# A change to a kernel

A Trainium2 kernel in raw Bass. Each change is traced through the code before it is run; then its result is given, and at the end why.

## The inputs

The reference program's inputs, by name, type and shape:

~~~text
L0_attn_hidden_states: float32 [4, 512, 128]
L0_attn_Wq: float32 [128, 128]
L0_attn_bq: float32 [128]
L0_attn_Wk: float32 [128, 128]
L0_attn_bk: float32 [128]
L0_attn_Wv: float32 [128, 128]
L0_attn_bv: float32 [128]
L0_attn_Wo: float32 [128, 128]
L0_attn_bo: float32 [128]
L0_attn_Weq: float32 [128, 128]
L0_attn_beq: float32 [128]
L0_attn_Wek: float32 [128, 128]
L0_attn_bek: float32 [128]
L0_attn_amp_w: float32 [16, 128]
L0_attn_amp_b: float32 [16]
L0_attn_ph_w: float32 [16, 128]
L0_attn_ph_b: float32 [16]
L0_attn_mix_w: float32 [16, 8, 8]
L0_attn_mix_b: float32 [16, 8]
L0_attn_ln_g: float32 [128]
L0_attn_ln_b: float32 [128]
L0_ffn_kernel: bfloat16 [128, 128]
L0_ffn_input_scale: float32 [1]
L0_ffn_kernel_scale: float32 [1]
L0_ffn_bias: bfloat16 [128]
~~~

## The kernel

This version passes the check below. Parts that the changes do not touch are left out, as marked.

~~~python
import concourse.bass as bass
from concourse import mybir
from contextlib import ExitStack
import math
fp32 = mybir.dt.float32
bf16 = mybir.dt.bfloat16
u32 = mybir.dt.uint32
ALU = mybir.AluOpType
ACT = mybir.ActivationFunctionType
B, S, D, H = 4, 512, 128, 16
HD = D // H
P = 128
NT = S // P
GH = 4
NG = H // GH
CH = 8
R = 2 * HD
TERMS = 6
KR = TERMS * R
MP = 3
SUP, DECAY, ENT, EPS = 0.3, 0.1, 0.5, 1e-5
SCALE = 1.0 / math.sqrt(HD)
NEG = -3.0e38
GROUPS = ((0, 3), (3 * R, 2), (5 * R, 1))
def attention_block(nc, hs, hsT, wqk, bqk, fac_q, fac_k, wv, wv_nat, mixbd, bv_col, mixb, wap, bap,
# ... lines 26 to 28 left out
    with ctx:
        def sb(name, shape, dt=fp32):
            return ctx.enter_context(nc.sbuf_tensor(name, shape, dt))
        def pb(name):
            return ctx.enter_context(nc.psum_tensor(name, [P, 512], fp32))
        def sem(name):
            return ctx.enter_context(nc.semaphore(name))
        hsT_sb = sb("hsT_sb", [P, B * S])
        hs_sb = sb("hs_sb", [P, B * NT, D])
# ... lines 38 to 44 left out
        bo_sb = sb("bo_sb", [P, D])
        g_sb = sb("g_sb", [P, D])
        b_sb = sb("b_sb", [P, D])
# ... lines 48 to 51 left out
        ss_sb = sb("ss_sb", [P, 1])
        fb_sb = sb("fb_sb", [P, D], bf16)
        id_sb = sb("id_sb", [P, P])
        idb_sb = sb("idb_sb", [P, P], bf16)
        fix_sb = sb("fix_sb", [P, P])
        km_sb = sb("km_sb", [P, 2])
# ... lines 58 to 63 left out
        Kst = sb("Kst", [P, NG, 2, GH, S], bf16)
        Kd = sb("Kd", [P, 2, 2, S], bf16)
# ... lines 66 to 72 left out
        PT = sb("PT", [P, 2, GH, S])
        V = sb("V", [P, B * NT, H, HD])
        Vst = sb("Vst", [P, 2, NT, GH, 32])
        CT = sb("CT", [P, NG, S])
        by_tile = lambda x: x[:, 0:NT * S].rearrange("p (t n) -> p t n", t=NT)
        on_diagonal = lambda x: x[:, :].rearrange("p (t n) -> p t n", t=NT)[:, :, 0:P]
        fixed, fixed_diag = by_tile(fixed_all), on_diagonal(fixed_all)
# ... lines 80 to 88 left out
        def lent(n):
            at[0] += n
            return early[:, at[0] - n:at[0]]
# ... lines 92 to 96 left out
        VS = [x.rearrange("p (i n) -> p i n", n=2 * D) for x in
              (Qst[:, NG - 1, :, :, :].rearrange("p f j n -> p (f j n)").bitcast(fp32),
               Rm[:, 1, :, :, :].rearrange("p j t n -> p (j t n)"))]
        HALF = B * NT // 2
        rden = sb("rden", [P, NT, H])
        x1 = sb("x1", [P, NT, D])
        x2 = sb("x2", [P, NT, D])
        st = sb("st", [P, NT, 6])
        mv = sb("mv", [P, NT, 2])
        ve = sb("ve", [P, NT])
        rstd = sb("rstd", [P, NT])
        q1 = sb("q1", [P, NT, D])
        q2 = sb("q2", [P, NT, D])
        cn = q1
        cnT = q2[:, :, :].rearrange("p t n -> p (t n)")
        xb = sb("xb", [P, NT, D], bf16)
        xq = sb("xq", [P, NT, D], bf16)
        xqT = sb("xqT", [P, S], bf16)
        SB = [pb(f"SB{i}") for i in range(3)]
        EB = pb("EB")
        ST = [pb("ST0"), pb("ST1")]
        CB = pb("CB")
        MB = pb("MB")
        VP = [CB, SB[2]]
        MBh = MB[:, :].bitcast(bf16)
        in_first = sem("in_first")
        in_rest = sem("in_rest")
        in_late = sem("in_late")
# ... lines 125 to 137 left out
        stacks_in = [sem(f"stacks_in{i}") for i in range(NG)]
        kd_ready = sem("kd_ready")
        e_ready = sem("e_ready")
        fixed_ready = sem("fixed_ready")
        s_ready = sem("s_ready")
# ... lines 143 to 152 left out
        ct_copied = sem("ct_copied")
        vp_ready = sem("vp_ready")
        vp_copied = sem("vp_copied")
        vprep = sem("vprep")
        vact = sem("vact")
        v_mixed = sem("v_mixed")
        c_pe = sem("c_pe")
        c_dve = sem("c_dve")
        c_pool = sem("c_pool")
        c_act = sem("c_act")
        k_dve = sem("k_dve")
        out_done = sem("out_done")
        passed = sem("passed")
        PE_C, DVE_C, POOL_C, ACT_C = 8, 59, 9, 2
        LAG = 6
        MAXIMA_AT = (0, 2)
        CONTEXT_AT = [(3, 0), (3, 2), (4, 0), (5, 3)]
        NORMED_AT, OUTPUT_AT, QUANTIZED_AT, FFN_AT = (6, 2), (7, 1), (13, 3), (14, 1)
        def piece(b, k):
            return 4 * b + (k - 1)
        def hold(eng, s, value):
            if isinstance(value, int):
                if value > 0:
                    eng.wait_ge(s, value)
            else:
                eng.wait_ge(s, value)
        def hold_apart(eng, s, value):
            hold(eng, s, value)
            if not isinstance(value, int):
                eng.sem_inc(passed, 1)
        block = ctx.enter_context(nc.Block())
        NFIRST, NREST, NLATE = 5, 12, 10
        LOADS = 8
        @block.sync
        def _(sp):
            def take(s, dst, src):
                sp.dma_start(dst, src).then_inc(s, 16)
# ... lines 190 to 207 left out
            def take_late():
                take(in_late, kern_sb[:, :], kern)
                take(in_late, sc_sb[:, 0:1], s_in.partition_broadcast(P))
                take(in_late, sc_sb[:, 1:2], s_k.partition_broadcast(P))
                for h_ in range(2):
                    take(in_late, hs_sb[:, h_ * 8:h_ * 8 + 8, :], hs.rearrange("(i p) d -> p i d", p=P)[:, h_ * 8:h_ * 8 + 8, :])
                take(in_late, wo_sb[:, :], wo)
                take(in_late, bo_sb[:, :], bo.partition_broadcast(P))
                take(in_late, g_sb[:, :], ln_g.partition_broadcast(P))
                take(in_late, b_sb[:, :], ln_b.partition_broadcast(P))
                take(in_late, fb_sb[:, :], fbias.partition_broadcast(P))
            def store(what, b, k, s):
                sp.dma_start(scratch[b, k % 2, k // 2].rearrange("f p r h n -> (r h) (f p) n"),
                             what.rearrange("p f a n -> p (f a) n")).then_inc(s, 16)
            def store_parts(b, k):
                hold_apart(sp, parts_ready, piece(b, k))
                store(parts[:, :, :, :], b, k, parts_stored)
# ... lines 225 to 260 left out
            def write_out(b):
                hold_apart(sp, c_dve, DVE_C * b + DVE_C)
                sp.dma_start(out[b].rearrange("(t p) d -> p t d", p=P), x1[:, :, :]).then_inc(out_done, 16)
            def body(b, first=False, last=False):
                for c in range(NG):
                    if not last:
                        store_parts(b + 1, c)
                    if not last or c == 0:
                        load_stacks(b, c + 3)
                if not first:
                    write_out(b - 1)
# ... lines 272 to 278 left out
        def _(pe):
            mm = nc.tensor.matmul
            def project(b, k, wait_sem, wait_value, bank=MB, done=proj_ready):
                hold(pe, wait_sem, wait_value)
                mm(bank[:, :], wqk_sb[:, k, :], hsT_sb[:, bass.ds(b * S, S)] if not isinstance(b, int)
                   else hsT_sb[:, b * S:b * S + S], start=True, stop=True).then_inc(done, 1)
            def entangled(b, c, j):
                g = c % NG
                if j == 0:
                    hold(pe, stacks_in[g], (LOADS * 16) * b + (LOADS * 16) * (1 + c // NG))
                hold(pe, kd_ready, 32 * b + (8 * c + 2 * j + 2))
                hold(pe, fixed_ready, 16 * b + (4 * c + j))
                for t in range(NT):
                    tile = slice(t * P, t * P + P)
                    e = mm(EB[:, tile], Qst[0:KR, g, 0, j, tile], Kd[0:KR, j % 2, 1, tile], start=True, stop=True)
                e.then_inc(e_ready, 1)
            def scores(b, c, j, t):
                g = c % NG
                tile = slice(t * P, t * P + P)
                i = 4 * j + t
                hold(pe, r_ready, 64 * b + (16 * c + (i - 2 if i else 0)))
                bank = SB[i % 3]
                s = mm(bank[:, tile], Qst[0:KR, g, 0, j, tile], Kd[0:KR, j % 2, 0, tile], start=True, stop=True)
                if t > 0:
                    s = mm(bank[:, 0:t * P], Qst[0:KR, g, 0, j, tile], Kst[0:KR, g, 0, j, 0:t * P],
                           start=True, stop=True)
                if t < NT - 1:
                    s = mm(bank[:, (t + 1) * P:S], Qst[0:KR, g, 1, j, tile],
                           Kst[0:KR, g, 1, j, (t + 1) * P:S], start=True, stop=True)
                s.then_inc(s_ready, 1)
            KM = KR + MP
            def scores_t(b, c, t, j):
                g = c % NG
                if t == 0 and j == 0:
                    hold(pe, mrows_in, 128 * b + 32 * (c + 1))
                    if isinstance(b, int) and b == c == 0:
                        pe.wait_ge(ones_set, 16 * (NG - 1))
                        pe.wait_ge(const_set, 5)
                    hold(pe, rm_ready, 16 * b + 4 * (c + 1))
                tile = slice(t * P, t * P + P)
                hold(pe, exp_ready, 64 * b + (16 * c + 4 * t + j - 1))
                bank = ST[j % 2]
                s = mm(bank[:, tile], Rm[:, c % 2, j, t, :], id_sb[:, :], start=True, stop=True, is_transpose=True)
                if t < NT - 1:
                    s = mm(bank[:, (t + 1) * P:S], Kst[0:KM, g, 0, j, tile], Qst[0:KM, g, 0, j, (t + 1) * P:S],
                           start=True, stop=True)
                if t > 0:
                    s = mm(bank[:, 0:t * P], Kst[0:KM, g, 1, j, tile], Qst[0:KM, g, 1, j, 0:t * P],
                           start=True, stop=True)
                s.then_inc(st_ready, 1)
            def contexts(b, c, t):
                if t == 0:
                    hold(pe, v_ready, 4 * b + (c + 1))
                    hold(pe, ct_copied, 4 * b + c)
                hold(pe, exp_ready, 64 * b + (16 * c + 4 * t + 4))
                for j in range(GH):
                    m = mm(CB[32 * j:32 * j + 32, :], Vst[:, c % 2, t, j, :], PT[:, t % 2, j, :],
                           start=(t == 0), stop=(t == NT - 1))
                m.then_inc(pv_ready, 1)
            def maxima_t(b, c, first):
                hold(pe, msplit, 16 * b + 4 * (c + 1))
                if first and c == 0:
                    hold(pe, early_split, 1)
                if not first and c in (1, 2):
                    hold(pe, c_dve, DVE_C * (b - 1) + (6, 9)[c - 1])
                mm(MBh[:, 0:P], mparts[:, :], idb_sb[:, :],
                   start=True, stop=True, is_transpose=True).then_inc(mt_ready, 1)
            def ending(b, slot, i):
                n = lambda x: PE_C * b + x
                after_dve = lambda x: hold(pe, c_dve, DVE_C * b + x)
                if (slot, i) in CONTEXT_AT:
                    t = CONTEXT_AT.index((slot, i))
                    if t == 0:
                        hold(pe, ct_copied, 4 * b + 4)
                    if t > 0:
                        after_dve(2 * t)
                    for g in range(NG):
                        m = mm(MB[:, g * P:g * P + P], CT[:, g, t * P:t * P + P], id_sb[:, :],
                               start=True, stop=True, is_transpose=True)
                    m.then_inc(c_pe, 1)
                if (slot, i) == NORMED_AT:
                    after_dve(8)
                    for t in range(NT):
                        m = mm(MB[:, t * P:t * P + P], cn[:, t, :], id_sb[:, :], start=True, stop=True, is_transpose=True)
                    m.then_inc(c_pe, 1)
                if (slot, i) == OUTPUT_AT:
                    hold(pe, c_act, ACT_C * b + 1)
                    for t in range(NT):
                        m = mm(MB[:, t * P:t * P + P], cnT[:, t * P:t * P + P], wo_sb[:, :], start=True, stop=True)
                    m.then_inc(c_pe, 1)
                if (slot, i) == QUANTIZED_AT:
                    after_dve(44)
                    for t in range(NT):
                        m = mm(MBh[:, t * P:t * P + P], xq[:, t, :], idb_sb[:, :], start=True, stop=True, is_transpose=True)
                    m.then_inc(c_pe, 1)
                if (slot, i) == (15, 3):
                    after_dve(45)
                if (slot, i) == FFN_AT:
                    hold(pe, c_act, ACT_C * b + 2)
                    for t in range(NT):
                        m = mm(MB[:, t * P:t * P + P], xqT[:, t * P:t * P + P], kq_sb[:, :], start=True, stop=True)
                    m.then_inc(c_pe, 1)
            pe.wait_ge(in_first, 16 * NFIRST)
            for k in range(4):
# ... lines 383 to 409 left out
            def step(b, c, t, first, last):
                for i in range(NT):
                    if not (last and c == NG - 1):
                        scores(b, c + 1, t, i)
                    n_ = 4 * (c + 1) + t + 1
                    if i == 3 and not (last and n_ >= H):
                        entangled(b, n_ // 4, n_ % 4)
                    k = 4 * t + i - LAG
                    if not (first and c == 0 and k < 0):
                        scores_t(b, c - (k < 0), k % 16 // 4, k % 4)
                    if i == 0 and not (first and c == 0 and t < 3):
                        contexts(b, c - (t < 3), (t - 3) % NT)
                    if (t, i) == MAXIMA_AT:
                        maxima_t(b, c, first)
                    if (t, i) == (1, 0) and not last:
                        project(b + 1, c, mt_copied, 4 * b + (c + 1))
                    if (t, i) == (1, 3) and not last:
                        hold(pe, proj_copied, piece(b + 1, c))
                    if not first:
                        ending(b - 1, 4 * c + t, i)
            def body(b, first=False, last=False):
                for c in range(NG):
                    for t in range(NT):
                        step(b, c, t, first, last)
# ... lines 434 to 440 left out
                scores_t(B - 1, NG - 1, k // 4, k % 4)
            contexts(B - 1, NG - 1, 2)
            contexts(B - 1, NG - 1, 3)
            for slot in range(16):
                for i in range(4):
                    ending(B - 1, slot, i)
        @block.scalar
        def _(act):
            def copy_proj(b, k, bank=MB):
                hold(act, proj_ready, piece(b, k))
                hold(act, faced_ready, piece(b, k) - 1)
                nc.scalar.activation(proj[:, :], bank[:, :], ACT.Identity, bias=bqk_sb[:, k:k + 1])\
                    .then_inc(proj_copied, 1)
            def cast_hi(b, k):
                hold(act, faced_ready, piece(b, k))
                hold(act, parts_stored, 64 * b + 16 * (k - 2))
                nc.scalar.activation(parts[:, :, 0, :], faced[:, :, :], ACT.Copy).then_inc(hi_ready, 1)
            def cast_mid(b, k):
                hold(act, left_ready, piece(b, k))
                nc.scalar.activation(parts[:, :, 1, :], faced[:, :, :], ACT.Copy).then_inc(mid_ready, 1)
            def place_maxima(b, c):
                hold(act, mt_copied, 4 * b + (c + 1))
                for f in range(2):
                    act.dma_start(Qst[KR:KR + MP, c, f, :, :].rearrange("p j n -> p (j n)"), mrows[:, :])\
                        .then_inc(mrows_in, 16)
            def exps(b, c, t, j):
                if j == 0:
                    hold(act, pv_ready, 16 * b + (4 * c + t - 1))
                hold(act, st_ready, 64 * b + (16 * c + 4 * t + j + 1))
                nc.scalar.activation(PT[:, t % 2, j, :], ST[j % 2][:, :], ACT.Exp).then_inc(exp_ready, 1)
            def copy_contexts(b, c):
                hold(act, pv_ready, 16 * b + 4 * (c + 1))
                if c == 0:
                    hold(act, c_pe, PE_C * b - 4)
                nc.scalar.activation(CT[:, c % NG, :], CB[:, :], ACT.Copy).then_inc(ct_copied, 1)
            def ending(b, slot):
                if slot == 7:
                    hold(act, c_pe, PE_C * b + 5)
                    nc.scalar.activation(cnT[:, :], MB[:, :], ACT.Copy).then_inc(c_act, 1)
                if slot == 14:
                    hold(act, c_pe, PE_C * b + 7)
                    nc.scalar.activation(xqT[:, :], MBh[:, 0:S], ACT.Copy).then_inc(c_act, 1)
            act.wait_ge(in_first, 16 * NFIRST)
            copy_proj(0, 2, SB[0])
            cast_hi(0, 2)
            copy_proj(0, 3, SB[1])
            cast_mid(0, 2)
            cast_hi(0, 3)
            cast_mid(0, 3)
            act.wait_ge(vprep, 4)
            co = lambda i: co_sb[:, i, :].rearrange("p (i h) -> p i h", h=H)
            nc.scalar.activation(co(0), ap_sb[:, :, 0:H], ACT.Exp, scale=-1.0).then_inc(vact, 1)
            nc.scalar.activation(co(1), ap_sb[:, :, H:2 * H], ACT.Tanh).then_inc(vact, 1)
            act.wait_ge(vact, 2)
            nc.scalar.activation(co_sb[:, 2, :], co_sb[:, 1, :], ACT.Sin, scale=math.pi).then_inc(vact, 1)
            act.wait_ge(const_set, 2)
            act.wait_ge(vprep, 5)
            nc.scalar.activation(co_sb[:, 3, :], co_sb[:, 3, :], ACT.Sin, scale=-math.pi, bias=halfpi[:, :])\
                .then_inc(vact, 1)
            def body(b, first=False, last=False):
                for c in range(NG):
                    for t in range(NT):
                        if not first:
                            ending(b - 1, 4 * c + t)
                        for j in range(GH):
                            k = 4 * t + j - LAG
                            if not (first and c == 0 and k < 0):
                                exps(b, c - (k < 0), k % 16 // 4, k % 4)
                            if (t, j) == (2, 1) and not (first and c == 0):
                                copy_contexts(b, c - 1)
                            if (t, j) == (0, 2):
                                place_maxima(b, c)
                            if not last and (t, j) == (1, 0):
                                copy_proj(b + 1, c)
                            if not last and (t, j) == (2, 0):
                                cast_hi(b + 1, c)
                            if not last and (t, j) == (3, 0):
                                cast_mid(b + 1, c)
# ... lines 519 to 528 left out
        def _(pool):
# ... lines 530 to 538 left out
            def split(b, k, step):
              if step == 0:
                hold(pool, proj_copied, piece(b, k))
                hold(pool, parts_ready, piece(b, k) - 1)
                both = proj[:, :].unsqueeze(1).broadcast_to([P, 2, S])
                nc.gpsimd.tensor_tensor(faced[:, :, :], both, fac_sb[k % 2][:, :, :], ALU.mult)\
                    .then_inc(faced_ready, 1)
              if step == 1:
                hold(pool, hi_ready, piece(b, k))
                nc.gpsimd.tensor_tensor(faced[:, :, :], faced[:, :, :], parts[:, :, 0, :], ALU.subtract)\
                    .then_inc(left_ready, 1)
              if step == 2:
                hold(pool, mid_ready, piece(b, k))
                nc.gpsimd.tensor_tensor(parts[:, :, 2, :], faced[:, :, :], parts[:, :, 1, :], ALU.subtract)\
                    .then_inc(parts_ready, 1)
            def less_maxima(b, c, j):
                g = c % NG
                hold(pool, r_ready, 16 * (4 * b) + (16 * c + 4 * j + 4))
                hold(pool, st_ready, 16 * (4 * b) + 16 * (c - 1))
                m = mx[:, g % 2, NT * j:NT * j + NT].unsqueeze(2).broadcast_to([P, NT, P])
                nc.gpsimd.tensor_tensor(Rm[:, g % 2, j, :, :], scored_diag[j % 2], m, ALU.subtract).then_inc(rm_ready, 1)
            def place_values(b, c):
                hold_apart(pool, pv_ready, 16 * b + 4 * (c - 1))
                if isinstance(b, int):
                    src = V[:, b * NT:b * NT + NT, c * GH:c * GH + GH, :]
                else:
                    src = V[:, bass.ds(b * NT, NT), c * GH:c * GH + GH, :]
                pool.tensor_copy(Vst[:, c % 2, :, :, 0:HD], src).then_inc(v_ready, 1)
            def ending(b, slot):
                def reciprocal_root(before, n):
                    hold_apart(pool, c_dve, DVE_C * b + before)
                    pool.tensor_scalar(ve[:, :], mv[:, :, 1], EPS, None, ALU.add).then_inc(c_pool, 1)
                    hold(pool, c_pool, POOL_C * b + n)
                    nc.gpsimd.tensor_tensor(rstd[:, :], ve[:, :], neghalf[:, :], ALU.pow).then_inc(c_pool, 1)
                rows = lambda x: x[:, :].unsqueeze(1).broadcast_to([P, NT, D])
                if slot == 8:
                    reciprocal_root(18, 1)
                if slot == 10:
                    hold(pool, c_dve, DVE_C * b + 22)
                    nc.gpsimd.tensor_tensor(x1[:, :, :], x1[:, :, :], rows(g_sb), ALU.mult).then_inc(c_pool, 1)
                    hold(pool, c_pool, POOL_C * b + 3)
                    nc.gpsimd.tensor_tensor(x1[:, :, :], x1[:, :, :], rows(b_sb), ALU.add).then_inc(c_pool, 1)
                    hold_apart(pool, c_pool, POOL_C * b + 4)
                    h_ = hs_sb[:, b * NT:b * NT + NT, :] if isinstance(b, int) else hs_sb[:, bass.ds(b * NT, NT), :]
                    nc.gpsimd.tensor_tensor(x1[:, :, :], x1[:, :, :], h_, ALU.add).then_inc(c_pool, 1)
                if slot == 11:
                    reciprocal_root(30, 6)
                if slot == 15:
                    reciprocal_root(55, 8)
            for k in (2, 3):
                for step in range(3):
                    split(0, k, step)
# ... lines 591 to 615 left out
            def body(b, first=False, last=False):
                for c in range(NG):
                    for j in range(GH):
                        if not first:
                            ending(b - 1, 4 * c + j)
                        if j == 0:
                            place_values(b, c)
                            if not last:
                                split(b + 1, c, 0)
                        if not (last and c == NG - 1):
                            less_maxima(b, c + 1, j)
                        if j in (1, 2) and not last:
                            split(b + 1, c, j)
# ... lines 629 to 635 left out
        def _(dve):
# ... lines 637 to 642 left out
            def early(ins):
                n_early[0] += 1
                ins.then_inc(early_split, 1)
                dve.wait_ge(early_split, n_early[0])
# ... lines 647 to 671 left out
            def link(ins):
                chain[0] += 1
                ins.then_inc(vprep, 1)
                dve.wait_ge(vprep, chain[0])
# ... lines 676 to 685 left out
            def klink(ins):
                kk[0] += 1
                ins.then_inc(k_dve, 1)
                dve.wait_ge(k_dve, kk[0])
            klink(v.tensor_copy(idb_sb[:, :], id_sb[:, :]))
            def quantize(dst, src, a, t1, t2, scale, step, part=(0, 9), n=None, base=0, settle=None):
                if n is not None and part[0] > 0:
                    n[0] = base + part[0]
                    settle()
                bits = lambda x: x.bitcast(u32)
                for k in range(*part):
                    if k == 0:
                        step(v.tensor_scalar(a, src, scale, None, ALU.mult))
                    if k == 1:
                        step(v.tensor_scalar(bits(t1), bits(a), 0x7F800000, None, ALU.bitwise_and))
                    if k == 2:
                        step(v.tensor_scalar(t1, t1, 2.0 ** -6, 1.5 * 2.0 ** 20, ALU.max, ALU.mult))
                    if k == 3:
                        step(v.tensor_tensor(a, a, t1, ALU.add))
                    if k == 4:
                        step(v.tensor_tensor(a, a, t1, ALU.subtract))
                    if k == 5:
                        step(v.tensor_tensor(t1, a, a, ALU.mult))
                    if k == 6:
                        step(v.tensor_scalar(t1, t1, 448.0 ** 2, 3e38, ALU.is_gt, ALU.mult))
                    if k == 7:
                        step(v.tensor_scalar(t1, t1, 3e38, 0.0, ALU.mult, ALU.mult))
                    if k == 8:
                        step(v.tensor_tensor(dst, a, t1, ALU.add))
            QUANTIZE_AT = ((0, 2), (2, 5), (5, 7), (7, 9))
            def quantize_kernel():
                dve.wait_ge(in_late, 16 * NLATE)
                klink(v.reciprocal(rs_sb[:, :], sc_sb[:, :]))
                klink(v.tensor_tensor(ss_sb[:, :], sc_sb[:, 0:1], sc_sb[:, 1:2], ALU.mult))
                quantize(kq_sb[:, :], kern_sb[:, :], q1[:, 0, :], q2[:, 0, :], None, rs_sb[:, 1:2], klink)
            def k_stacks(b, c, j):
                g = c % NG
                if j == 0:
                    hold(dve, stacks_in[g], (LOADS * 16) * b + (LOADS * 16) * (1 + c // NG))
                hold(dve, s_ready, 64 * b + (16 * c + 4 * j - 4))
                for s in range(2):
                    v.tensor_scalar(Kd[0:KR, j % 2, s, :], Kst[0:KR, g, 0, j, :], km_sb[0:KR, s:s + 1], None, ALU.mult)\
                        .then_inc(kd_ready, 1)
            def fix_diagonal(b, c, j):
                hold(dve, e_ready, 16 * b + (4 * c + j + 1))
                hold(dve, r_ready, 64 * b + (16 * c + 4 * j))
                v.tensor_tensor(fixed_diag, EB[:, :].rearrange("p (t n) -> p t n", t=NT), bc(fix_sb), ALU.mult)\
                    .then_inc(fixed_ready, 1)
            def complete(b, c, j, t):
                g = c % NG
                hold_apart(dve, s_ready, 64 * b + (16 * c + 4 * j + t + 1))
                if t == 0:
                    hold_apart(dve, fixed_ready, 16 * b + (4 * c + j + 1))
                    hold_apart(dve, rm_ready, 16 * b + (4 * c + j - 1))
                v.tensor_tensor_reduce(out=scored[j % 2][:, t, :], in0=SB[(4 * j + t) % 3][:, :], in1=fixed[:, t, :], scale=1.0,
                                       scalar=NEG, op0=ALU.add, op1=ALU.max,
                                       accum_out=mx[:, g % 2, NT * j + t:NT * j + t + 1]).then_inc(r_ready, 1)
# ... lines 743 to 756 left out
            def copy_maxima(b, c):
                hold(dve, mt_ready, 4 * b + (c + 1))
                hold(dve, mrows_in, 128 * b + 32 * c)
                v.tensor_copy(mrows[:, :], MBh[0:MP * GH * NT, 0:P]).then_inc(mt_copied, 1)
            def ending(b, slot, i):
                n = [0]
                done = lambda x: DVE_C * b + x
                def step(ins, chained=True):
                    n[0] += 1
                    ins.then_inc(c_dve, 1)
                    if chained:
                        settle()
                def settle():
                    hold_apart(dve, c_dve, done(n[0]))
                def stats(x, at):
                    n[0] = at
                    settle()
                    for t in range(NT):
                        step(v.bn_stats(st[:, t, :], x[:, t, :]), False)
                def aggregate(at):
                    n[0] = at
                    settle()
                    for t in range(NT):
                        step(v.bn_aggr(mv[:, t, :], st[:, t, :]), False)
                def normalize(dst, x, at, ready):
                    n[0] = at
                    settle()
                    hold_apart(dve, c_pool, POOL_C * b + ready)
                    for t in range(NT):
                        step(v.tensor_scalar(dst[:, t, :], x[:, t, :], mv[:, t, 0:1], rstd[:, t:t + 1],
                                             ALU.subtract, ALU.mult), False)
                product = MB[:, :].rearrange("p (t n) -> p t n", t=NT)
                here = (slot, i)
                if here in ((3, 1), (3, 3), (4, 0), (6, 0)):
                    t = ((3, 1), (3, 3), (4, 0), (6, 0)).index(here)
                    hold(dve, c_pe, PE_C * b + t + 1)
                    parts_ = MB[:, :].rearrange("p (h n) -> p h n", n=32)
                    n[0] = 2 * t
                    v.reciprocal(rden[:, t, :], parts_[:, :, HD]).then_inc(c_dve, 1)
                    n[0] += 1
                    hold(dve, c_dve, done(n[0]))
                    step(v.tensor_tensor(cn[:, t, :].rearrange("p (h d) -> p h d", d=HD), parts_[:, :, 0:HD],
                                         rden[:, t, :].unsqueeze(2).broadcast_to([P, H, HD]), ALU.mult), False)
                if here == (7, 3):
                    hold(dve, c_pe, PE_C * b + 6)
                    hold(dve, out_done, 16 * b + 16)
                    n[0] = 8
                    step(v.tensor_tensor(x1[:, :, :], product, bc(bo_sb), ALU.add))
                    h_ = hs_sb[:, b * NT:b * NT + NT, :] if isinstance(b, int) else hs_sb[:, bass.ds(b * NT, NT), :]
                    step(v.tensor_tensor(x1[:, :, :], x1[:, :, :], h_, ALU.add), False)
                if here == (8, 1):
                    stats(x1, 10)
                if here == (8, 2):
                    aggregate(14)
                if here == (9, 1):
                    normalize(x1, x1, 18, 2)
                if here == (11, 0):
                    hold_apart(dve, c_pool, POOL_C * b + 5)
                    stats(x1, 22)
                if here == (11, 1):
                    aggregate(26)
                if here == (11, 3):
                    normalize(x2, x1, 30, 7)
                if slot == 12:
                    if i == 0:
                        n[0] = 34
                        settle()
                        step(v.tensor_copy(xb[:, :, :], x2[:, :, :]))
                    quantize(xq[:, :, :], xb[:, :, :], q1[:, :, :], q2[:, :, :], None, rs_sb[:, 0:1], step,
                             QUANTIZE_AT[i], n, 35, settle)
                if here == (14, 3):
                    hold(dve, c_pe, PE_C * b + PE_C)
                    n[0] = 44
                    step(v.tensor_scalar(xb[:, :, :], product, ss_sb[:, 0:1], None, ALU.mult))
                    step(v.tensor_tensor(xb[:, :, :], xb[:, :, :], bc(fb_sb), ALU.add))
                    step(v.tensor_tensor(x2[:, :, :], x2[:, :, :], xb[:, :, :], ALU.add), False)
                if here == (15, 0):
                    stats(x2, 47)
                if here == (15, 1):
                    aggregate(51)
                if here == (15, 3):
                    normalize(x1, x2, 55, 9)
            k_stacks(0, 0, 0)
            for j in range(GH):
                fix_diagonal(0, 0, j)
# ... lines 842 to 846 left out
            def body(b, first=False, last=False):
                for c in range(NG):
                    more = not (last and c == NG - 1)
                    for j in range(GH):
                        n_ = 4 * (c + 1) + j + 1
                        if more:
                            fix_diagonal(b, c + 1, j)
                        for t in range(NT):
                            if more:
                                complete(b, c + 1, j, t)
                            if j == 0 and t == 1:
                                copy_maxima(b, c)
                            if t == 1 and not (last and n_ >= H):
                                k_stacks(b, n_ // 4, n_ % 4)
                            if not first:
                                ending(b - 1, 4 * c + j, t)
                    if more:
                        split_maxima(b, c + 1)
                    if first and c == 0:
                        quantize_kernel()
            body(0, first=True)
            with dve.Fori(1, B - 1) as b:
                body(b)
            body(B - 1, last=True)
            for slot in range(16):
                for i in range(4):
                    ending(B - 1, slot, i)
def _constants(np):
# ... lines 875 to 887 left out
def kernel(**inputs):
# ... lines 889 to 895 left out
    def chunked(x, kind):
        return x.reshape(H // CH, CH, HD, *x.shape[1:]).swapaxes(1, 2)
    def rows(plain, entangled):
        x = np.concatenate([chunked(plain, 0), chunked(entangled, 1)], axis=1)
        return x.reshape(H // CH, P, *x.shape[3:])
# ... lines 901 to 918 left out
    args = {n.removeprefix("in_"): nc.dram_tensor(n, x.shape, mybir.dt.from_np(x.dtype), kind="ExternalInput").ap()
            for n, x in arrays.items()}
    scratch = nc.dram_tensor("stacks", (B, 2, H // CH, 2, 3, R, CH, S), bf16, kind="Internal").ap()
    out = nc.dram_tensor("out", (B, S, D), fp32, kind="ExternalOutput").ap()
# ... lines 923 to 926 left out
~~~

## The check

Each version is built for the chip and then run in the instruction-level simulator with its race detector on. The run must end, and the outputs must be finite and agree with the reference within bounds. A version can fail by a data race, a semaphore race, a deadlock, NaN or inf, wrong values, a read of memory that it has not written, or a refusal by the build. The simulator fills memory that was never written with NaN and refuses most reads of bytes that still belong to an earlier tile.

## Change 1, to the kernel above

~~~diff
--- before.py
+++ after.py
@@ -73,7 +73,7 @@
         PT = sb("PT", [P, 2, GH, S])
         V = sb("V", [P, B * NT, H, HD])
         Vst = sb("Vst", [P, 2, NT, GH, 32])
-        CT = sb("CT", [P, NG, S])
+        CT = sb("CT", [P, 2, S])
         by_tile = lambda x: x[:, 0:NT * S].rearrange("p (t n) -> p t n", t=NT)
         on_diagonal = lambda x: x[:, :].rearrange("p (t n) -> p t n", t=NT)[:, :, 0:P]
         fixed, fixed_diag = by_tile(fixed_all), on_diagonal(fixed_all)
@@ -98,7 +98,10 @@
               (Qst[:, NG - 1, :, :, :].rearrange("p f j n -> p (f j n)").bitcast(fp32),
                Rm[:, 1, :, :, :].rearrange("p j t n -> p (j t n)"))]
         HALF = B * NT // 2
-        rden = sb("rden", [P, NT, H])
+        rden = sb("rden", [P, NT, GH])
+        cn = sb("cn", [P, NT, D])
+        hs_bo = sb("hs_bo", [P, NT, D])
+        hs_b = sb("hs_b", [P, NT, D])
         x1 = sb("x1", [P, NT, D])
         x2 = sb("x2", [P, NT, D])
         st = sb("st", [P, NT, 6])
@@ -107,7 +110,6 @@
         rstd = sb("rstd", [P, NT])
         q1 = sb("q1", [P, NT, D])
         q2 = sb("q2", [P, NT, D])
-        cn = q1
         cnT = q2[:, :, :].rearrange("p t n -> p (t n)")
         xb = sb("xb", [P, NT, D], bf16)
         xq = sb("xq", [P, NT, D], bf16)
@@ -156,6 +158,9 @@
         vprep = sem("vprep")
         vact = sem("vact")
         v_mixed = sem("v_mixed")
+        ctx_turned = sem("ctx_turned")
+        ctx_normed = sem("ctx_normed")
+        kd_too = sem("kd_too")
         c_pe = sem("c_pe")
         c_dve = sem("c_dve")
         c_pool = sem("c_pool")
@@ -163,11 +168,10 @@
         k_dve = sem("k_dve")
         out_done = sem("out_done")
         passed = sem("passed")
-        PE_C, DVE_C, POOL_C, ACT_C = 8, 59, 9, 2
+        PE_C, DVE_C, POOL_C, ACT_C = 4, 50, 10, 2
         LAG = 6
         MAXIMA_AT = (0, 2)
-        CONTEXT_AT = [(3, 0), (3, 2), (4, 0), (5, 3)]
-        NORMED_AT, OUTPUT_AT, QUANTIZED_AT, FFN_AT = (6, 2), (7, 1), (13, 3), (14, 1)
+        NORMED_AT, OUTPUT_AT, QUANTIZED_AT, FFN_AT = (3, 2), (6, 1), (13, 3), (14, 1)
         def piece(b, k):
             return 4 * b + (k - 1)
         def hold(eng, s, value):
@@ -286,7 +290,7 @@
                 g = c % NG
                 if j == 0:
                     hold(pe, stacks_in[g], (LOADS * 16) * b + (LOADS * 16) * (1 + c // NG))
-                hold(pe, kd_ready, 32 * b + (8 * c + 2 * j + 2))
+                hold(pe, kd_ready, 16 * b + (4 * c + j + 1))
                 hold(pe, fixed_ready, 16 * b + (4 * c + j))
                 for t in range(NT):
                     tile = slice(t * P, t * P + P)
@@ -298,6 +302,8 @@
                 i = 4 * j + t
                 hold(pe, r_ready, 64 * b + (16 * c + (i - 2 if i else 0)))
                 bank = SB[i % 3]
+                if t == 0:
+                    hold(pe, kd_too, 16 * b + (4 * c + j + 1))
                 s = mm(bank[:, tile], Qst[0:KR, g, 0, j, tile], Kd[0:KR, j % 2, 0, tile], start=True, stop=True)
                 if t > 0:
                     s = mm(bank[:, 0:t * P], Qst[0:KR, g, 0, j, tile], Kst[0:KR, g, 0, j, 0:t * P],
@@ -339,25 +345,22 @@
                 hold(pe, msplit, 16 * b + 4 * (c + 1))
                 if first and c == 0:
                     hold(pe, early_split, 1)
-                if not first and c in (1, 2):
-                    hold(pe, c_dve, DVE_C * (b - 1) + (6, 9)[c - 1])
+                if not first and c == 1:
+                    hold(pe, c_act, ACT_C * (b - 1) + 1)
                 mm(MBh[:, 0:P], mparts[:, :], idb_sb[:, :],
                    start=True, stop=True, is_transpose=True).then_inc(mt_ready, 1)
+            def turn_contexts(b, c, last_product):
+                hold(pe, ct_copied, 4 * b + (c + 1))
+                hold(pe, c_dve, last_product)
+                for t in range(NT):
+                    m = mm(MB[:, t * P:t * P + P], CT[:, c % 2, t * P:t * P + P], id_sb[:, :],
+                           start=True, stop=True, is_transpose=True)
+                m.then_inc(ctx_turned, 1)
             def ending(b, slot, i):
                 n = lambda x: PE_C * b + x
                 after_dve = lambda x: hold(pe, c_dve, DVE_C * b + x)
-                if (slot, i) in CONTEXT_AT:
-                    t = CONTEXT_AT.index((slot, i))
-                    if t == 0:
-                        hold(pe, ct_copied, 4 * b + 4)
-                    if t > 0:
-                        after_dve(2 * t)
-                    for g in range(NG):
-                        m = mm(MB[:, g * P:g * P + P], CT[:, g, t * P:t * P + P], id_sb[:, :],
-                               start=True, stop=True, is_transpose=True)
-                    m.then_inc(c_pe, 1)
                 if (slot, i) == NORMED_AT:
-                    after_dve(8)
+                    hold(pe, ctx_normed, 8 * b + 8)
                     for t in range(NT):
                         m = mm(MB[:, t * P:t * P + P], cn[:, t, :], id_sb[:, :], start=True, stop=True, is_transpose=True)
                     m.then_inc(c_pe, 1)
@@ -367,12 +370,10 @@
                         m = mm(MB[:, t * P:t * P + P], cnT[:, t * P:t * P + P], wo_sb[:, :], start=True, stop=True)
                     m.then_inc(c_pe, 1)
                 if (slot, i) == QUANTIZED_AT:
-                    after_dve(44)
+                    after_dve(35)
                     for t in range(NT):
                         m = mm(MBh[:, t * P:t * P + P], xq[:, t, :], idb_sb[:, :], start=True, stop=True, is_transpose=True)
                     m.then_inc(c_pe, 1)
-                if (slot, i) == (15, 3):
-                    after_dve(45)
                 if (slot, i) == FFN_AT:
                     hold(pe, c_act, ACT_C * b + 2)
                     for t in range(NT):
@@ -425,6 +426,9 @@
                         project(b + 1, c, mt_copied, 4 * b + (c + 1))
                     if (t, i) == (1, 3) and not last:
                         hold(pe, proj_copied, piece(b + 1, c))
+                    if (t, i) == (3, 0) and not (first and c == 0):
+                        product = {1: 1, 3: 36}.get(c, 0)
+                        turn_contexts(b, c - 1, DVE_C * (b - 1) + product if product and not first else 0)
                     if not first:
                         ending(b - 1, 4 * c + t, i)
             def body(b, first=False, last=False):
@@ -441,6 +445,7 @@
                 scores_t(B - 1, NG - 1, k // 4, k % 4)
             contexts(B - 1, NG - 1, 2)
             contexts(B - 1, NG - 1, 3)
+            turn_contexts(B - 1, NG - 1, 0)
             for slot in range(16):
                 for i in range(4):
                     ending(B - 1, slot, i)
@@ -463,6 +468,13 @@
                 for f in range(2):
                     act.dma_start(Qst[KR:KR + MP, c, f, :, :].rearrange("p j n -> p (j n)"), mrows[:, :])\
                         .then_inc(mrows_in, 16)
+            def k_alone(b, c, j):
+                g = c % NG
+                if j == 0:
+                    hold(act, stacks_in[g], (LOADS * 16) * b + (LOADS * 16) * (1 + c // NG))
+                hold(act, s_ready, 64 * b + (16 * c + 4 * j - 4))
+                nc.scalar.activation(Kd[0:KR, j % 2, 0, :], Kst[0:KR, g, 0, j, :], ACT.Copy, scale=km_sb[0:KR, 0:1])\
+                    .then_inc(kd_too, 1)
             def exps(b, c, t, j):
                 if j == 0:
                     hold(act, pv_ready, 16 * b + (4 * c + t - 1))
@@ -470,15 +482,14 @@
                 nc.scalar.activation(PT[:, t % 2, j, :], ST[j % 2][:, :], ACT.Exp).then_inc(exp_ready, 1)
             def copy_contexts(b, c):
                 hold(act, pv_ready, 16 * b + 4 * (c + 1))
-                if c == 0:
-                    hold(act, c_pe, PE_C * b - 4)
-                nc.scalar.activation(CT[:, c % NG, :], CB[:, :], ACT.Copy).then_inc(ct_copied, 1)
+                hold(act, ctx_turned, 4 * b + (c - 1))
+                nc.scalar.activation(CT[:, c % 2, :], CB[:, :], ACT.Copy).then_inc(ct_copied, 1)
             def ending(b, slot):
-                if slot == 7:
-                    hold(act, c_pe, PE_C * b + 5)
+                if slot == 4:
+                    hold(act, c_pe, PE_C * b + 1)
                     nc.scalar.activation(cnT[:, :], MB[:, :], ACT.Copy).then_inc(c_act, 1)
                 if slot == 14:
-                    hold(act, c_pe, PE_C * b + 7)
+                    hold(act, c_pe, PE_C * b + 3)
                     nc.scalar.activation(xqT[:, :], MBh[:, 0:S], ACT.Copy).then_inc(c_act, 1)
             act.wait_ge(in_first, 16 * NFIRST)
             copy_proj(0, 2, SB[0])
@@ -487,6 +498,7 @@
             cast_mid(0, 2)
             cast_hi(0, 3)
             cast_mid(0, 3)
+            act.wait_ge(in_rest, 16 * NREST)
             act.wait_ge(vprep, 4)
             co = lambda i: co_sb[:, i, :].rearrange("p (i h) -> p i h", h=H)
             nc.scalar.activation(co(0), ap_sb[:, :, 0:H], ACT.Exp, scale=-1.0).then_inc(vact, 1)
@@ -497,6 +509,8 @@
             act.wait_ge(vprep, 5)
             nc.scalar.activation(co_sb[:, 3, :], co_sb[:, 3, :], ACT.Sin, scale=-math.pi, bias=halfpi[:, :])\
                 .then_inc(vact, 1)
+            for n_ in range(GH + 1):
+                k_alone(0, n_ // GH, n_ % GH)
             def body(b, first=False, last=False):
                 for c in range(NG):
                     for t in range(NT):
@@ -506,6 +520,9 @@
                             k = 4 * t + j - LAG
                             if not (first and c == 0 and k < 0):
                                 exps(b, c - (k < 0), k % 16 // 4, k % 4)
+                            n_ = 4 * (c + 1) + t + 1
+                            if j == 1 and not (last and n_ >= H):
+                                k_alone(b, n_ // 4, n_ % 4)
                             if (t, j) == (2, 1) and not (first and c == 0):
                                 copy_contexts(b, c - 1)
                             if (t, j) == (0, 2):
@@ -571,20 +588,24 @@
                     hold(pool, c_pool, POOL_C * b + n)
                     nc.gpsimd.tensor_tensor(rstd[:, :], ve[:, :], neghalf[:, :], ALU.pow).then_inc(c_pool, 1)
                 rows = lambda x: x[:, :].unsqueeze(1).broadcast_to([P, NT, D])
+                h_ = hs_sb[:, b * NT:b * NT + NT, :] if isinstance(b, int) else hs_sb[:, bass.ds(b * NT, NT), :]
+                if slot == 1:
+                    if isinstance(b, int):
+                        pool.wait_ge(in_late, 16 * NLATE)
+                    nc.gpsimd.tensor_tensor(hs_bo[:, :, :], h_, rows(bo_sb), ALU.add).then_inc(c_pool, 1)
+                if slot == 2:
+                    nc.gpsimd.tensor_tensor(hs_b[:, :, :], h_, rows(b_sb), ALU.add).then_inc(c_pool, 1)
                 if slot == 8:
-                    reciprocal_root(18, 1)
-                if slot == 10:
-                    hold(pool, c_dve, DVE_C * b + 22)
+                    reciprocal_root(9, 3)
+                if slot == 9:
+                    hold(pool, c_dve, DVE_C * b + 13)
                     nc.gpsimd.tensor_tensor(x1[:, :, :], x1[:, :, :], rows(g_sb), ALU.mult).then_inc(c_pool, 1)
-                    hold(pool, c_pool, POOL_C * b + 3)
-                    nc.gpsimd.tensor_tensor(x1[:, :, :], x1[:, :, :], rows(b_sb), ALU.add).then_inc(c_pool, 1)
-                    hold_apart(pool, c_pool, POOL_C * b + 4)
-                    h_ = hs_sb[:, b * NT:b * NT + NT, :] if isinstance(b, int) else hs_sb[:, bass.ds(b * NT, NT), :]
-                    nc.gpsimd.tensor_tensor(x1[:, :, :], x1[:, :, :], h_, ALU.add).then_inc(c_pool, 1)
+                    hold_apart(pool, c_pool, POOL_C * b + 5)
+                    nc.gpsimd.tensor_tensor(x1[:, :, :], x1[:, :, :], hs_b[:, :, :], ALU.add).then_inc(c_pool, 1)
                 if slot == 11:
-                    reciprocal_root(30, 6)
+                    reciprocal_root(21, 7)
                 if slot == 15:
-                    reciprocal_root(55, 8)
+                    reciprocal_root(46, 9)
             for k in (2, 3):
                 for step in range(3):
                     split(0, k, step)
@@ -712,7 +733,8 @@
                         step(v.tensor_scalar(t1, t1, 3e38, 0.0, ALU.mult, ALU.mult))
                     if k == 8:
                         step(v.tensor_tensor(dst, a, t1, ALU.add))
-            QUANTIZE_AT = ((0, 2), (2, 5), (5, 7), (7, 9))
+            QUANTIZE_AT = {(12, 0): (0, 1), (12, 1): (1, 3), (12, 2): (3, 4), (12, 3): (4, 5), (13, 0): (5, 6),
+                           (13, 1): (6, 8), (13, 2): (8, 9)}
             def quantize_kernel():
                 dve.wait_ge(in_late, 16 * NLATE)
                 klink(v.reciprocal(rs_sb[:, :], sc_sb[:, :]))
@@ -723,9 +745,8 @@
                 if j == 0:
                     hold(dve, stacks_in[g], (LOADS * 16) * b + (LOADS * 16) * (1 + c // NG))
                 hold(dve, s_ready, 64 * b + (16 * c + 4 * j - 4))
-                for s in range(2):
-                    v.tensor_scalar(Kd[0:KR, j % 2, s, :], Kst[0:KR, g, 0, j, :], km_sb[0:KR, s:s + 1], None, ALU.mult)\
-                        .then_inc(kd_ready, 1)
+                v.tensor_scalar(Kd[0:KR, j % 2, 1, :], Kst[0:KR, g, 0, j, :], km_sb[0:KR, 1:2], None, ALU.mult)\
+                    .then_inc(kd_ready, 1)
             def fix_diagonal(b, c, j):
                 hold(dve, e_ready, 16 * b + (4 * c + j + 1))
                 hold(dve, r_ready, 64 * b + (16 * c + 4 * j))
@@ -758,6 +779,15 @@
                 hold(dve, mt_ready, 4 * b + (c + 1))
                 hold(dve, mrows_in, 128 * b + 32 * c)
                 v.tensor_copy(mrows[:, :], MBh[0:MP * GH * NT, 0:P]).then_inc(mt_copied, 1)
+            def norm_contexts(b, c):
+                hold(dve, ctx_turned, 4 * b + (c + 1))
+                whole = MB[:, :].rearrange("p (t h n) -> p t h n", t=NT, n=32)
+                v.reciprocal(rden[:, :, :], whole[:, :, :, HD]).then_inc(ctx_normed, 1)
+                hold(dve, ctx_normed, 8 * b + (2 * c + 1))
+                g = c % NG
+                v.tensor_tensor(cn[:, :, g * GH * HD:(g + 1) * GH * HD].rearrange("p t (h d) -> p t h d", d=HD),
+                                whole[:, :, :, 0:HD], rden[:, :, :].unsqueeze(3).broadcast_to([P, NT, GH, HD]),
+                                ALU.mult).then_inc(ctx_normed, 1)
             def ending(b, slot, i):
                 n = [0]
                 done = lambda x: DVE_C * b + x
@@ -787,55 +817,46 @@
                                              ALU.subtract, ALU.mult), False)
                 product = MB[:, :].rearrange("p (t n) -> p t n", t=NT)
                 here = (slot, i)
-                if here in ((3, 1), (3, 3), (4, 0), (6, 0)):
-                    t = ((3, 1), (3, 3), (4, 0), (6, 0)).index(here)
-                    hold(dve, c_pe, PE_C * b + t + 1)
-                    parts_ = MB[:, :].rearrange("p (h n) -> p h n", n=32)
-                    n[0] = 2 * t
-                    v.reciprocal(rden[:, t, :], parts_[:, :, HD]).then_inc(c_dve, 1)
-                    n[0] += 1
-                    hold(dve, c_dve, done(n[0]))
-                    step(v.tensor_tensor(cn[:, t, :].rearrange("p (h d) -> p h d", d=HD), parts_[:, :, 0:HD],
-                                         rden[:, t, :].unsqueeze(2).broadcast_to([P, H, HD]), ALU.mult), False)
+                if here == (6, 3):
+                    hold(dve, c_pe, PE_C * b + 2)
+                    hold_apart(dve, c_pool, POOL_C * b + 1)
+                    hold_apart(dve, out_done, 16 * b + 16)
+                    step(v.tensor_tensor(x1[:, :, :], product, hs_bo[:, :, :], ALU.add), False)
+                if here == (7, 2):
+                    stats(x1, 1)
                 if here == (7, 3):
-                    hold(dve, c_pe, PE_C * b + 6)
-                    hold(dve, out_done, 16 * b + 16)
-                    n[0] = 8
-                    step(v.tensor_tensor(x1[:, :, :], product, bc(bo_sb), ALU.add))
-                    h_ = hs_sb[:, b * NT:b * NT + NT, :] if isinstance(b, int) else hs_sb[:, bass.ds(b * NT, NT), :]
-                    step(v.tensor_tensor(x1[:, :, :], x1[:, :, :], h_, ALU.add), False)
-                if here == (8, 1):
-                    stats(x1, 10)
+                    aggregate(5)
                 if here == (8, 2):
-                    aggregate(14)
-                if here == (9, 1):
-                    normalize(x1, x1, 18, 2)
-                if here == (11, 0):
-                    hold_apart(dve, c_pool, POOL_C * b + 5)
-                    stats(x1, 22)
-                if here == (11, 1):
-                    aggregate(26)
-                if here == (11, 3):
-                    normalize(x2, x1, 30, 7)
-                if slot == 12:
-                    if i == 0:
-                        n[0] = 34
-                        settle()
-                        step(v.tensor_copy(xb[:, :, :], x2[:, :, :]))
+                    normalize(x1, x1, 9, 4)
+                if here == (10, 2):
+                    hold_apart(dve, c_pool, POOL_C * b + 6)
+                    stats(x1, 13)
+                if here == (10, 3):
+                    aggregate(17)
+                if here == (11, 2):
+                    normalize(x2, x1, 21, 8)
+                if here == (12, 0):
+                    n[0] = 25
+                    settle()
+                    step(v.tensor_copy(xb[:, :, :], x2[:, :, :]))
+                if here in QUANTIZE_AT:
                     quantize(xq[:, :, :], xb[:, :, :], q1[:, :, :], q2[:, :, :], None, rs_sb[:, 0:1], step,
-                             QUANTIZE_AT[i], n, 35, settle)
+                             QUANTIZE_AT[here], n, 26, settle)
+                if here == (14, 2):
+                    hold(dve, c_pe, PE_C * b + PE_C)
+                    n[0] = 35
+                    step(v.tensor_scalar(xb[:, :, :], product, ss_sb[:, 0:1], None, ALU.mult), False)
                 if here == (14, 3):
-                    hold(dve, c_pe, PE_C * b + PE_C)
-                    n[0] = 44
-                    step(v.tensor_scalar(xb[:, :, :], product, ss_sb[:, 0:1], None, ALU.mult))
+                    n[0] = 36
+                    settle()
                     step(v.tensor_tensor(xb[:, :, :], xb[:, :, :], bc(fb_sb), ALU.add))
                     step(v.tensor_tensor(x2[:, :, :], x2[:, :, :], xb[:, :, :], ALU.add), False)
                 if here == (15, 0):
-                    stats(x2, 47)
+                    stats(x2, 38)
                 if here == (15, 1):
-                    aggregate(51)
+                    aggregate(42)
                 if here == (15, 3):
-                    normalize(x1, x2, 55, 9)
+                    normalize(x1, x2, 46, 10)
             k_stacks(0, 0, 0)
             for j in range(GH):
                 fix_diagonal(0, 0, j)
@@ -858,6 +879,8 @@
                                 copy_maxima(b, c)
                             if t == 1 and not (last and n_ >= H):
                                 k_stacks(b, n_ // 4, n_ % 4)
+                            if (j, t) == (3, 1) and not (first and c == 0):
+                                norm_contexts(b, c - 1)
                             if not first:
                                 ending(b - 1, 4 * c + j, t)
                     if more:
@@ -868,6 +891,7 @@
             with dve.Fori(1, B - 1) as b:
                 body(b)
             body(B - 1, last=True)
+            norm_contexts(B - 1, NG - 1)
             for slot in range(16):
                 for i in range(4):
                     ending(B - 1, slot, i)
~~~

### Trace

1. The diff, in order.
 - `CT` shrinks from `NG` to 2 slots. `rden` becomes [P, NT, GH]. `cn`, `hs_bo` and `hs_b` are new, so `cn` leaves `q1`.
 - New semaphores are `ctx_turned`, `ctx_normed` and `kd_too`. `PE_C, DVE_C, POOL_C, ACT_C` become 4, 50, 10, 2.
 - PE: `entangled` waits one `kd_ready` per head. `scores` waits `kd_too`. `maxima_t` waits `c_act` at c=1 only. `turn_contexts` is added at (3, 0) of each chunk but the first and once in the tail. The CONTEXT block and `after_dve(45)` at (15, 3) go.
 - ACT: `k_alone` is added, `copy_contexts` waits `ctx_turned`, the cnT copy moves to slot 4, and an `in_rest` wait is added.
 - Pool: `hs_bo` at slot 1, `hs_b` at slot 2, gain step at slot 9.
 - DVE: `norm_contexts` at (3, 1) and in the tail, the ending is renumbered, quantize is spread over slots 12 and 13.

2. Do the DVE counts reach 50? The (6, 3) add is 1; stats 2–5; aggregate 6–9; normalize 10–13; stats 14–17; aggregate 18–21; normalize 22–25; copy 26; quantize 27–35; scalar product 36; two adds 37–38; stats 39–42; aggregate 43–46; normalize 47–50. `write_out` waits DVE_C*b + 50. The starts 1, 5, 9, 13, 17, 21, 25, 26, 35, 36, 38, 42, 46 all agree.

3. Pool counts: slot 1 gives 1, slot 2 gives 2, slot 8 gives 3 and 4, slot 9 gives 5 and 6, slot 11 gives 7 and 8, slot 15 gives 9 and 10. `reciprocal_root(9, 3)`, `(21, 7)`, `(46, 9)` and the DVE waits 4, 6, 8, 10 match. PE raises `c_pe` four times: NORMED, OUTPUT, QUANTIZED, FFN. ACT waits 1 and 3; DVE waits 2 and 4.

4. Does Pool read `hs_sb` and `bo_sb` before they land? Inside the Fori, `b` is not an int, so `pool.wait_ge(in_late, ...)` is skipped. DVE waits `in_late` in `quantize_kernel` after chunk 0 of body 0, and Pool's later `less_maxima` waits `r_ready` from DVE instructions beyond that. That chain precedes slot 1 of body 1. Overwriting `hs_bo` a batch later follows the Pool wait on c_dve 9, past the read at 1.

5. Kd halves. For n = 4c + j, `k_alone` and `k_stacks` each wait s_ready 64b + 4n − 4, so all scores of head n−2, the last user of slot n%2, are done. Both counts are 16b + n + 1. The ACT prelude runs n = 0..4 with waits −4, 0, 4, 8, 12; body 0 then starts at n = 5 (c=0, t=0). The bf16 Copy with `scale=km_sb[0:KR, 0:1]` is an ordinary per-partition scale. `km_sb` is not among the printed late loads; its load line is left out, and both `in_first` and `in_rest` are awaited. The PE prelude that uses these heads is left out.

6. CT slots. `copy_contexts(b, c)` waits ctx_turned 4b + c − 1, which is the turn of (b, c−2), the former user of slot c%2. At b=1, c=−1 the slot is 1, as for c=3. `turn_contexts` waits ct_copied 4b + c + 1. ACT copies at (2, 1), PE turns at (3, 0), and `contexts` index 3 is issued at (2, 0), so there is no cycle.

7. `norm_contexts` layout: MB holds t·128 + h·32 + n, matching "p (t h n)" with n=32. HD is 8, so column 8 is the denominator and `cn` columns start at 32g. The reciprocal raises `ctx_normed` to 8b + 2c + 1, and the product waits for it. NORMED waits 8b + 8. VectorE reads one PSUM tensor per instruction here, which is legal.

8. Bank MB inside the bodies. Middle trip, body 1, chunk 0: `maxima_t` (0, 2), `project` (1, 0) after `mt_copied`, hold `proj_copied` (1, 3), turn of (0, 3) at (3, 0), NORMED at (3, 2) after ctx_normed 8. Chunk 1: `maxima_t` waits c_act 1, OUTPUT at (6, 1), turn at (7, 0) after c_dve 1. Chunk 3: QUANTIZED after 35, FFN after c_act 2, turn at (15, 0) after c_dve 36.

9. What keeps `maxima_t(b, c+1)` from overwriting MB while `norm_contexts(b, c−1)` reads it? `hold(pe, msplit, ...)` waits for `split_maxima`, issued on DVE at the chunk's end, behind the norm at (3, 1). The Trainium skill's page on PSUM calls the VectorE queue strict FIFO, and its VectorE page says the next op does not start until the pipe empties. The reader is therefore done when the later increment arrives. `split_maxima` itself is left out, but `msplit` gates the transposed data it produces. This ordering exists only where a `split_maxima` follows.

10. The last body therefore needs its own trace. With b = 3, c = 3, `more` is False, so there is no `complete`, `fix_diagonal` or `split_maxima`. PE at (3, 0) runs `turn_contexts(3, 2, 50*2 + 36)`, writing all of MB and raising ctx_turned to 15. DVE at (3, 1) runs `norm_contexts(3, 2)`: it waits 15, then reads MB twice, raising ctx_normed to 29 and 30.

11. PE continues with the remaining `scores_t`, `contexts(B - 1, NG - 1, 2)`, the same with 3, then `turn_contexts(B - 1, NG - 1, 0)`. That call writes MB again. Its waits are ct_copied 16 and `hold(pe, c_dve, 0)`, which issues nothing since 0 is an int not above 0. Does any path carry ctx_normed 30 to it?
 - ct_copied 16 comes from ACT's `copy_contexts(3, 3)`, which waits pv_ready 64 and ctx_turned 14. Neither comes from DVE after the norm.
 - The remaining `scores_t` wait exp_ready; `exps` waits st_ready and pv_ready, a PE–ACT loop. `rm_ready` and `mrows_in` are waited at t=0, j=0, well before.
 - `contexts` waits exp_ready; `v_ready` belongs to t == 0.
 - `ending(2, 15, i)` on PE now does nothing, since `after_dve(45)` at (15, 3) was removed.
 - In the tail, `NORMED_AT` waits ctx_normed 32, but only after this turn.
 The tails on lines 434–440 and 519–528 are partly left out; being unchanged, they cannot name `ctx_normed`. No printed line orders the pair.

12. The pair is a TensorE write and VectorE reads of the same MB bytes on all partitions. In elapsed time the exps may usually let DVE finish, but DVE also carries the batch-2 ending and no semaphore holds PE back. The PSUM page says two engines on one bank × quadrant raise a collision, and semaphores must guard by bank. A check of ordering finds this whatever the timing.

13. Remaining places: the next turn's reader, `norm_contexts(3, 3)`, waits ctx_turned 16, and NORMED waits its 32. Growth is 6144 bytes per partition for `cn`, `hs_bo` and `hs_b`, less 4096 for CT and 192 for `rden`; the total cannot be formed from the printed lines. No deadlock appears: OUTPUT needs c_act 1 from slot 4, and turn (7, 0) needs the DVE add at (6, 3), whose scores precede it.

14. The counts, slots and steady-state bank hand-offs hold. The one fault met is the final `turn_contexts`, which overwrites MB with nothing ordering it after `norm_contexts(B - 1, 2)`. A data race on that PSUM bank is the expected first failure.

Verdict before the run: it fails with a data race (chance of passing: 10 in 100).

### Result

The version failed with a data race.

~~~text
PsumBankConflict: PSUM bank conflict (core 0): PE WRITE(MB) and the earlier DVE READ(MB) both use PSUM bank 7, partitions 0-31, and nothing orders them: the earlier instruction is DVE instruction #934 and engine PE is only synchronized with DVE instructions through #926.
Prior Instruction I-5803 : DVE TensorTensor wait:S[ctx_normed]>=29 out=[dt.float32@cn_set+64:[[512, 128], [128, 4], [1, 32]]] in=[dt.float32@MB_set:[[512, 128], [32, 16], [1, 8]], dt.float32@rden_set:[[16, 128], [1, 16], [0, 8]]] op=AluOpType.mult  update:S[ctx_normed]++1
Current Instruction I-2835 :  PE Matmult wait:S[ct_copied]>=16 out=[dt.float32@MB_set:[[512, 128], [1, 128]]] in=[dt.float32@id_sb_set:[[128, 128], [1, 128]], dt.float32@CT_set+512:[[1024, 128], [1, 128]]] start_tensor_calc=True stop_tensor_calc=True is_transpose=True tile_size=(128, 128) tile_position=(0, 0) 
~~~

## Trying a fix

Step 11 found this fault. DVE #934, waiting ctx_normed>=29, is the product of `norm_contexts(3, 2)`; the PE Matmult waiting ct_copied>=16 is the tail's `turn_contexts(B - 1, NG - 1, 0)`. That turn needs ctx_normed 30; elsewhere `msplit` or a later wait already orders the bank.

~~~diff
--- before.py
+++ after.py
@@ -446,4 +446,5 @@
             contexts(B - 1, NG - 1, 2)
             contexts(B - 1, NG - 1, 3)
+            hold(pe, ctx_normed, 8 * (B - 1) + 2 * (NG - 1))
             turn_contexts(B - 1, NG - 1, 0)
             for slot in range(16):
~~~

The wait value is 8*3 + 2*3 = 30, raised by the product of `norm_contexts(3, 2)`, so both MB reads precede the turn. DVE needs only ctx_turned 15 for it, which PE raised earlier, so no cycle arises; increments 31 and 32 come after the turn. The remaining risk is a hidden fault in the batch 3 ending, whose printed counts and MB hand-offs agree. Chance of passing: 88 in 100.

The patched version passed the check.

The run confirms that the new wait closes the race; the patched version was not run on a chip. It cures the fault, giving up the last turn's overlap with that product. "DVE needs only ctx_turned 15" is false: the product also waits ctx_normed 29, behind DVE's c_pe 12, all raised earlier. "`msplit`" leans on the left-out `split_maxima`; a `ctx_normed` wait in `maxima_t` would make that order explicit.

## Why change 1 failed

The deciding fact is in the message: PE is synchronized with DVE only through #926. Before the change the tail turned contexts only inside `ending`, where each turn after the first waited for the previous DVE product through `after_dve(2 * t)`. The Trainium skill's PSUM page says that a TensorE write meeting a VectorE read in one bank and quadrant raises an error and spoils the read. On a chip the product could thus read wrong data; this was not run there.

The trace in hindsight. The forecast was right, and by the real cause. Steps 10 and 11 decided it, and their numbers hold when recounted.

Step 9 is false in "the next op does not start until the pipe empties" taken as proof: the VectorE page adds that an op that is not held starts earlier and that the gap is no data-visibility fence. Step 9 also leans on the unprinted `split_maxima`, as it says; step 11 leans on partly hidden tails. The message settles the latter's doubt. The patched version still relies on DVE's order and `msplit` where `maxima_t` takes the bank after `norm_contexts`, which the check accepted; `NORMED_AT` has its own `ctx_normed` wait. Step 5's unseen `km_sb` load stays unprinted; the repair does not touch it.

To carry over. When a buffer, here a PSUM bank, is handed back through an indirect chain, trace the last iteration and the tail separately: a guarded instruction that vanishes there (`more` False) takes its ordering along, and `hold` with a value of 0 issues no wait.
